# Earlier issue of the query projections and of the postponed-row gathers in the two attention steps, with the buffer counts rebalanced

A Trainium2 kernel in Tile, reviewed for correctness before it was run.

## The reference

~~~python
import numpy as np
import jax
import jax.numpy as jnp
def _softmax(x, axis=-1):
    return jax.nn.softmax(x, axis=axis)
def _gelu(x):
    return jax.nn.gelu(x, approximate=True)
def _silu(x):
    return jax.nn.silu(x)
def _sigmoid(x):
    return jax.nn.sigmoid(x)
def _layernorm(x, axis=-1, eps=1e-5):
    m = jnp.mean(x, axis=axis, keepdims=True)
    v = jnp.var(x, axis=axis, keepdims=True)
    return (x - m) / jnp.sqrt(v + eps)
def _scatter_add(tgt, idx, src, axis=0):
    return tgt.at[idx].add(src)
def _segment_sum(src, seg, n):
    return jax.ops.segment_sum(src, seg, n)
kernel_name = 'mk_adj_resnorm_d4_adj_256_1f9602'
def setup_inputs(seed: int = 0):
    np.random.seed(seed)
    _w = jnp.asarray
    def _rec_inputs():
        import jax
        import jax.numpy as jnp
        _gk = jax.random.key(seed)
        x = -0.0002928 + 1 * jax.random.normal(jax.random.fold_in(_gk, 1), (4096, 256), jnp.float32)
        _a = jax.random.bernoulli(jax.random.fold_in(_gk, 2), 0.00390625, (4096, 4096))
        _a = jnp.logical_or(_a, jnp.swapaxes(_a, -1, -2))
        _a = jnp.logical_or(_a, jnp.eye(4096, dtype=bool))
        _af = _a.astype(jnp.float32)
        adj = _af
        return x, adj
    x, adj = _rec_inputs()
    def _L0_gnn_setup():
        import jax, jax.numpy as jnp
        import numpy as np
        N = 16384
        D_IN = 256
        D_OUT = 256
        EDGE_P = 0.002
        key = jax.random.key(seed)
        k1, k2, k3 = jax.random.split(key, 3)
        x = jax.random.normal(k1, (N, D_IN), dtype=jnp.float32)
        adj = (jax.random.uniform(k2, (N, N), dtype=jnp.float32) < EDGE_P).astype(jnp.float32)
        W = jax.random.normal(k3, (2 * D_IN, D_OUT), dtype=jnp.float32) * (1.0 / np.sqrt(2 * D_IN))
        b = jnp.zeros((D_OUT,), dtype=jnp.float32)
        return {'x': x, 'adj': adj, 'W': W, 'b': b}
    _L0_gnn_all = _L0_gnn_setup()
    _L0_gnn_in = {k: v for k, v in _L0_gnn_all.items() if k in ('W', 'b', )}
    del _L0_gnn_all
    def _L1_gnn_setup():
        import jax, jax.numpy as jnp
        import numpy as np
        D_IN = 256
        D_ATTN = 64
        STEPS = 2
        TOP_P = 0.9
        TAU = 1.0
        LN_EPS = 1e-05
        N_NODES = 8192
        def _top_p_attention(X, W1, W2, W3):
            q = X @ W1.T @ W2.T
            k = X @ W3.T
            logits = q @ k.T / TAU
            probs = jax.nn.softmax(logits, axis=-1)
            idx = jnp.argsort(-probs, axis=-1)
            sp = jnp.take_along_axis(probs, idx, axis=-1)
            cs = jnp.cumsum(sp, axis=-1)
            keep_sorted = cs - sp < TOP_P
            rows = jnp.arange(probs.shape[0])[:, None]
            mask = jnp.zeros(probs.shape, dtype=bool).at[rows, idx].set(keep_sorted)
            A = probs * mask
            return A / jnp.maximum(A.sum(-1, keepdims=True), 1e-12)
        key = jax.random.key(seed)
        ks = jax.random.split(key, 8)
        N, d, da, steps = (N_NODES, D_IN, D_ATTN, STEPS)
        X = jax.random.normal(ks[0], (N, d), dtype=jnp.float32)
        S = jax.random.uniform(ks[1], (N, N), dtype=jnp.float32)
        W1 = jax.random.normal(ks[2], (da, d), dtype=jnp.float32) / np.sqrt(d)
        W2 = jax.random.normal(ks[3], (da, da), dtype=jnp.float32) / np.sqrt(da)
        W3 = jax.random.normal(ks[4], (da, d), dtype=jnp.float32) / np.sqrt(d)
        U1 = jax.random.normal(ks[5], (steps, d, d), dtype=jnp.float32) / np.sqrt(d)
        U2 = jax.random.normal(ks[6], (steps, d, d), dtype=jnp.float32) / np.sqrt(d)
        ln_g = jnp.ones((d,), dtype=jnp.float32)
        ln_b = jnp.zeros((d,), dtype=jnp.float32)
        return {'X': X, 'S': S, 'W1': W1, 'W2': W2, 'W3': W3, 'U1': U1, 'U2': U2, 'ln_g': ln_g, 'ln_b': ln_b}
    _L1_gnn_all = _L1_gnn_setup()
    _L1_gnn_in = {k: v for k, v in _L1_gnn_all.items() if k in ('W1', 'W2', 'W3', 'U1', 'U2', 'ln_g', 'ln_b', )}
    del _L1_gnn_all
    def _L2_gnn_setup():
        import jax, jax.numpy as jnp
        import numpy as np
        N = 8192
        D = 256
        OUT = 256
        AVG_DEG = 32
        key = jax.random.key(seed)
        k1, k2, k3, k4, k5 = jax.random.split(key, 5)
        node_features = jax.random.normal(k1, (N, D), dtype=jnp.float32)
        edge_features = jax.random.normal(k2, (N, N), dtype=jnp.float32)
        u = jax.random.uniform(k3, (N, N), dtype=jnp.float32)
        adj = jnp.where(u < AVG_DEG / N, 1.0, 0.0).astype(jnp.float32)
        stdv = 1.0 / np.sqrt(OUT)
        weight = jax.random.uniform(k4, (2 * D + 1, OUT), minval=-stdv, maxval=stdv, dtype=jnp.float32)
        bias = jax.random.uniform(k5, (OUT,), minval=-stdv, maxval=stdv, dtype=jnp.float32)
        return {'node_features': node_features, 'edge_features': edge_features, 'adj': adj, 'weight': weight, 'bias': bias}
    _L2_gnn_all = _L2_gnn_setup()
    _L2_gnn_in = {k: v for k, v in _L2_gnn_all.items() if k in ('weight', 'bias', )}
    del _L2_gnn_all
    def _L3_gnn_setup():
        import jax, jax.numpy as jnp
        import numpy as np
        N = 8192
        IN_DIM = 256
        OUT_DIM = 256
        key = jax.random.key(seed)
        k1, k2, k3, k4 = jax.random.split(key, 4)
        x = jax.random.normal(k1, (N, IN_DIM), dtype=jnp.float32)
        adj = jax.random.uniform(k2, (N, N), dtype=jnp.float32)
        bound = 1.0 / np.sqrt(IN_DIM)
        W = jax.random.uniform(k3, (IN_DIM, OUT_DIM), dtype=jnp.float32, minval=-bound, maxval=bound)
        b = jax.random.uniform(k4, (OUT_DIM,), dtype=jnp.float32, minval=-bound, maxval=bound)
        return {'x': x, 'adj': adj, 'W': W, 'b': b}
    _L3_gnn_all = _L3_gnn_setup()
    _L3_gnn_in = {k: v for k, v in _L3_gnn_all.items() if k in ('W', 'b', )}
    del _L3_gnn_all
    return {
        "x": x,
        "adj": adj,
        "L0_gnn_W": _L0_gnn_in["W"],
        "L0_gnn_b": _L0_gnn_in["b"],
        "L1_gnn_W1": _L1_gnn_in["W1"],
        "L1_gnn_W2": _L1_gnn_in["W2"],
        "L1_gnn_W3": _L1_gnn_in["W3"],
        "L1_gnn_U1": _L1_gnn_in["U1"],
        "L1_gnn_U2": _L1_gnn_in["U2"],
        "L1_gnn_ln_g": _L1_gnn_in["ln_g"],
        "L1_gnn_ln_b": _L1_gnn_in["ln_b"],
        "L2_gnn_weight": _L2_gnn_in["weight"],
        "L2_gnn_bias": _L2_gnn_in["bias"],
        "L3_gnn_W": _L3_gnn_in["W"],
        "L3_gnn_b": _L3_gnn_in["b"],
    }
def reference(x, adj, L0_gnn_W, L0_gnn_b, L1_gnn_W1, L1_gnn_W2, L1_gnn_W3, L1_gnn_U1, L1_gnn_U2, L1_gnn_ln_g, L1_gnn_ln_b, L2_gnn_weight, L2_gnn_bias, L3_gnn_W, L3_gnn_b):
    import jax
    import jax.numpy as jnp
    def _L0_gnn_ref(x, adj, W, b):
        import jax, jax.numpy as jnp
        import numpy as np
        N = 16384
        D_IN = 256
        D_OUT = 256
        EDGE_P = 0.002
        deg = jnp.sum(adj, axis=1, keepdims=True)
        agg = adj @ x / jnp.maximum(deg, 1.0)
        h = jnp.concatenate([x, agg], axis=-1)
        return jax.nn.relu(h @ W + b)
    def _L1_gnn_ref(X, S, W1, W2, W3, U1, U2, ln_g, ln_b):
        import jax, jax.numpy as jnp
        import numpy as np
        D_IN = 256
        D_ATTN = 64
        STEPS = 2
        TOP_P = 0.9
        TAU = 1.0
        LN_EPS = 1e-05
        N_NODES = 8192
        def _top_p_attention(X, W1, W2, W3):
            q = X @ W1.T @ W2.T
            k = X @ W3.T
            logits = q @ k.T / TAU
            probs = jax.nn.softmax(logits, axis=-1)
            idx = jnp.argsort(-probs, axis=-1)
            sp = jnp.take_along_axis(probs, idx, axis=-1)
            cs = jnp.cumsum(sp, axis=-1)
            keep_sorted = cs - sp < TOP_P
            rows = jnp.arange(probs.shape[0])[:, None]
            mask = jnp.zeros(probs.shape, dtype=bool).at[rows, idx].set(keep_sorted)
            A = probs * mask
            return A / jnp.maximum(A.sum(-1, keepdims=True), 1e-12)
        N = X.shape[0]
        R = S + jnp.eye(N, dtype=X.dtype)
        R = R / R.sum(-1, keepdims=True)
        Z = jnp.zeros_like(X)
        Xf = X
        Xa = X
        for n in range(STEPS):
            A = _top_p_attention(Xa, W1, W2, W3)
            Xf = R @ Xf
            Xa = A @ Xa
            Z = Z + Xf @ U1[n].T + Xa @ U2[n].T
        h = X + Z
        mu = h.mean(-1, keepdims=True)
        var = jnp.mean((h - mu) ** 2, axis=-1, keepdims=True)
        return (h - mu) / jnp.sqrt(var + LN_EPS) * ln_g + ln_b
    def _L2_gnn_ref(node_features, edge_features, adj, weight, bias):
        import jax, jax.numpy as jnp
        import numpy as np
        N = 8192
        D = 256
        OUT = 256
        AVG_DEG = 32
        neighbor_node_features = adj @ node_features
        neighbor_edge_features = jnp.einsum('ij,ji->i', adj, edge_features)[:, None]
        support = jnp.concatenate((node_features, neighbor_node_features, neighbor_edge_features), axis=1)
        return support @ weight + bias
    def _L3_gnn_ref(x, adj, W, b):
        import jax, jax.numpy as jnp
        import numpy as np
        N = 8192
        IN_DIM = 256
        OUT_DIM = 256
        n = adj.shape[0]
        A_hat = adj + jnp.eye(n, dtype=adj.dtype)
        degree = A_hat.sum(axis=1)
        d_inv_sqrt = degree ** (-0.5)
        A_norm = A_hat * d_inv_sqrt[:, None] * d_inv_sqrt[None, :]
        out = A_norm @ x
        out = out @ W + b
        return jax.nn.relu(out)
    x = _layernorm(x + _L0_gnn_ref(x, adj, L0_gnn_W, L0_gnn_b), axis=-1)
    x = _layernorm(x + _L1_gnn_ref(x, adj, L1_gnn_W1, L1_gnn_W2, L1_gnn_W3, L1_gnn_U1, L1_gnn_U2, L1_gnn_ln_g, L1_gnn_ln_b), axis=-1)
    x = _layernorm(x + _L2_gnn_ref(x, adj, adj, L2_gnn_weight, L2_gnn_bias), axis=-1)
    x = _layernorm(x + _L3_gnn_ref(x, adj, L3_gnn_W, L3_gnn_b), axis=-1)
    return x
~~~

## The kernel before

This version passed the check below.

Parts that the change does not touch are left out, as marked.

~~~python
import math
from contextlib import ExitStack
import numpy as np
import concourse.bass as bass
import concourse.tile as tile
from concourse import mybir
from concourse.masks import make_identity
from concourse._compat import with_exitstack
F32 = mybir.dt.float32
I32 = mybir.dt.int32
U8 = mybir.dt.uint8
F32R = mybir.dt.float32r
AF = mybir.ActivationFunctionType
ALU = mybir.AluOpType
AX = mybir.AxisListType
PSUM = bass.MemoryType.PSUM
DRAM = bass.MemoryType.DRAM
P = 128
D = 256
DA = 64
STEPS = 2
TOP_P = 0.9
LN_EPS = 1e-5
UPPER = -4096
BITS_HI = 0x3F800001
ALL_BITS = 30
NG = 16
PROBES = 5
LATER = (1, 4)
KEPT = 16
MATCHES_LATER = 3
MATCHES = 1
PAD = 8 * MATCHES_LATER
AIM = 0.65
TINY = 1e-18
@with_exitstack
def gnn_stack(ctx, tc, x, adjt, adjn, w0, b0, w1, w2t, w3t, u1t, u2t, ln_g, ln_b, w2, b2, w3, b3, out):
    nc = tc.nc
    N = x.shape[0]
    NT = N // P
    LC = min(512, N)
    NLC = N // LC
    JP = min(8, NT)
    NJP = NT // JP
    J0 = min(4, NT)
    BITS_LO = int(np.array(0.09 / N, np.float32).view(np.int32))
    const = ctx.enter_context(tc.tile_pool(name="const", bufs=1))
    xpool = ctx.enter_context(tc.tile_pool(name="xpool", bufs=1))
    hpool = ctx.enter_context(tc.tile_pool(name="hpool", bufs=1))
    work = ctx.enter_context(tc.tile_pool(name="work", bufs=2))
    dram = ctx.enter_context(tc.tile_pool(name="dram", bufs=1, space=DRAM))
    ps_two = ctx.enter_context(tc.tile_pool(name="ps_two", bufs=1, space=PSUM))
    ps_acc = ctx.enter_context(tc.tile_pool(name="ps_acc", bufs=1, space=PSUM))
    ps_tr = ctx.enter_context(tc.tile_pool(name="ps_tr", bufs=2, space=PSUM))
    ps_lg = ctx.enter_context(tc.tile_pool(name="ps_lg", bufs=2, space=PSUM))
    mm_bank = ps_two.tile([P, 2, D], F32, name="mm_bank")
    acc_bank = ps_two.tile([P, 2, D], F32, name="acc_bank")
# ... lines 58 to 61 left out
    def load_bcast(pool, src, name):
        t = pool.tile([P, src.shape[0]], F32, name=name)
        nc.scalar.dma_start(t, src[None, :].to_broadcast([P, src.shape[0]]))
        return t
    keys = ExitStack()
    kS = keys.enter_context(tc.tile_pool(name="keys", bufs=1)).tile([P, N], F32R, name="kS")
    ident = const.tile([P, P], F32, name="ident")
    make_identity(nc, ident)
    ones_col = const.tile([P, 1], F32, name="ones_col")
    nc.vector.memset(ones_col, 1.0)
    mhalf = const.tile([P, 1], F32, name="mhalf")
    nc.vector.memset(mhalf, -0.5)
    rs = const.tile([P, NT], F32, name="rs")
    dinv = const.tile([P, NT], F32, name="dinv")
    nef = const.tile([P, NT], F32, name="nef")
    wq_sb = const.tile([P, 2, 2 * DA], F32, name="wq_sb")
    w3t_sb = const.tile([P, 2, 2 * DA], F32, name="w3t_sb")
    x1_d = dram.tile([N, D], F32, name="x1_d")
    x1b_d = dram.tile([N, D], F32, name="x1b_d")
    x2_d = dram.tile([N + P, D], F32, name="x2_d")
    x3_d = dram.tile([N, D], F32, name="x3_d")
    xa_d = dram.tile([N + P, D], F32, name="xa_d")
    xf_d = dram.tile([N, D], F32, name="xf_d")
    list_d = [dram.tile([N + P, 1], I32, name=f"list{n}_d") for n in range(STEPS)]
    h_d = dram.tile([N + P, D], F32, name="h_d")
    k_d = dram.tile([N + P, P], F32, name="k_d")
    def rows(t, it):
        return t[it * P : (it + 1) * P, :]
    def all_rows(t):
        return t.rearrange("(t p) d -> p t d", p=P)
    def load_w(pool, src, name):
        t = pool.tile([P, src.shape[0] // P, src.shape[1]], F32, name=name)
        nc.scalar.dma_start(t, src.rearrange("(c p) o -> p c o", p=P))
        return t
    def adj_piece(pool, src, it, c, tag, jp=JP, bufs=4):
        t = pool.tile([P, jp, P], F32R, tag=tag, name=f"{tag}_{it}_{c}", bufs=bufs)
        nc.gpsimd.dma_start(t, src[it, :, c * jp : (c + 1) * jp, :])
        return t
    def split(up, dst, src):
        nc.vector.tensor_scalar(up, src.bitcast(I32), UPPER, None, op0=ALU.bitwise_and)
        nc.scalar.copy(dst[:, :, :D], up.bitcast(F32))
        nc.vector.tensor_sub(dst[:, :, D:], src, up.bitcast(F32))
    def load_halves(scratch, src, queue):
        xh = hpool.tile([P, NT, 2 * D], F32R, tag="H", name="xh")
        W = J0 * D
        for c in range(NT // J0):
            s = slice(c * J0, (c + 1) * J0)
            t, up = (scratch[:, k * W : (k + 1) * W].rearrange("p (j d) -> p j d", d=D) for k in (c % 2, 2 + c % 2))
            if queue is None:
                t = src[:, s, :]
            else:
                queue.dma_start(t, all_rows(src)[:, s, :])
            split(up.bitcast(I32), xh[:, s, :], t)
        return xh
    def adj_matmul(pool, acc, it, halves, jp, each=None):
        for c in range(NT // jp):
# ... lines 118 to 123 left out
    def transposed(*srcs):
        n = 2 * len(srcs)
        ps = ps_tr.tile([P, 4, P], F32, tag="tr", name="tr")
# ... lines 127 to 129 left out
        t = work.tile([P, 4, P], F32, tag="xt", name="xt")
        nc.scalar.copy(t[:, :n, :], ps[:, :n, :])
        return t
    def ln_stats(t):
        st = work.tile([P, 6], F32, tag="bn6", name="bn6")
        nc.vector.bn_stats(st, t)
        mv = work.tile([P, 2], F32, tag="bn2", name="bn2")
        nc.vector.bn_aggr(mv, st)
        ve = work.tile([P, 1], F32, tag="ve", name="ve")
        nc.vector.tensor_scalar(ve, mv[:, 1:2], LN_EPS, None, op0=ALU.add)
        r = work.tile([P, 1], F32, tag="rstd", name="rstd")
        nc.gpsimd.tensor_tensor(r, ve, mhalf, op=ALU.pow)
        return mv, r
    def ln_apply(dst, t, stats):
        mv, r = stats
        nc.vector.tensor_scalar(dst, t, mv[:, 0:1], r, op0=ALU.subtract, op1=ALU.mult)
    def upper(ps):
        up = work.tile([P, P], I32, tag="upk", name="upk", bufs=1)
        nc.vector.tensor_scalar(up, ps.bitcast(I32), UPPER, None, op0=ALU.bitwise_and)
        return up.bitcast(F32)
    def make_keys(xt, dst):
        ps = half("mm")
# ... lines 152 to 156 left out
    with tc.tile_pool(name="l0", bufs=1) as l0, tc.tile_pool(name="l0w", bufs=2) as l0w:
        x0h = load_halves(l0.tile([P, 4 * J0 * D], F32, name="scratch"), x, nc.scalar)
# ... lines 159 to 161 left out
        w1_sb = l0.tile([DA, D], F32, name="w1_sb")
        nc.scalar.dma_start(w1_sb, w1)
        w2t_sb = l0.tile([DA, DA], F32, name="w2t_sb")
# ... lines 165 to 172 left out
        x1 = xpool.tile([P, NT, D], F32, tag="X", name="x1")
        def l0_main(it):
            acc = ps_acc.tile([P, 512], F32, tag=("acc", "nef")[it % 2], name="acc")
            W = J0 * P
            sums = l0w.tile([P, W], F32, tag="sums", name="sums")
            def partial(c, a):
# ... lines 179 to 184 left out
                if c + 1 == NJP:
                    for k in (W // 2, W // 4):
                        nc.vector.tensor_add(sums[:, :k], sums[:, :k], sums[:, k : 2 * k])
            adj_matmul(l0w, acc, it, lambda jt: x0h[:, jt, :], JP, partial)
            return acc, sums
        def l0_degrees(it, sums):
            pd = half("acc")
            nc.tensor.matmul(pd[:, 0:1], sums[:, :P], ones_col, start=True, stop=True)
            deg = pd[:, 0:1]
            rd = work.tile([P, 1], F32, tag="rdeg", name="rdeg")
            nc.vector.tensor_scalar(rd, deg, 1.0, None, op0=ALU.max)
            nc.vector.reciprocal(rd, rd)
            d1 = work.tile([P, 1], F32, tag="deg1", name="deg1")
            nc.vector.tensor_scalar(d1, deg, 1.0, None, op0=ALU.add)
            nc.vector.reciprocal(rs[:, it : it + 1], d1)
            nc.gpsimd.tensor_tensor(dinv[:, it : it + 1], d1, mhalf, op=ALU.pow)
            return rd
        def l0_agg(acc, rd):
            agg = l0w.tile([P, D], F32, tag="agg", name="agg")
            nc.scalar.activation(agg, acc[:, :D], AF.Copy, scale=rd)
            nc.vector.scalar_tensor_tensor(agg, acc[:, D:], rd, agg, op0=ALU.mult, op1=ALU.add)
            return agg
        def l0_end(it, agg):
            xi = l0w.tile([P, D], F32, tag="x0i", name="x0i")
# ... lines 209 to 213 left out
            t = l0w.tile([P, D], F32, tag="t", name="t")
# ... lines 215 to 217 left out
            x1b = l0w.tile([P, D], F32, tag="x1b", name="x1b")
            nc.vector.tensor_add(x1b, x1[:, it, :], lb_sb)
            nc.sync.dma_start(rows(x1_d, it), x1[:, it, :])
            nc.sync.dma_start(rows(x1b_d, it), x1b)
        def l0_keys(it):
# ... lines 223 to 233 left out
    with tc.tile_pool(name="l1", bufs=1, reuse_waits="tile") as l1:
        cur = {"late": False, "n": 0, "nef_done": False}
        FIRST = [[range(k * NT // 16, (k + 1) * NT // 16) for k in range(2)]]
        FIRST.append([range(5 * NT // 32, 8 * NT // 32), range(8 * NT // 32, 11 * NT // 32)])
        ones_sq = l1.tile([P, P], F32, name="ones_sq")
        nc.vector.memset(ones_sq, 1.0)
        before = l1.tile([P, P], F32, name="before")
        nc.gpsimd.affine_select(before, ones_sq, pattern=[[1, P]], compare_op=ALU.is_gt, fill=0.0, base=0,
                                channel_multiplier=-1)
        ident_r = l1.tile([P, P], F32R, name="ident_r")
        nc.vector.tensor_copy(ident_r, ident)
        upto = l1.tile([P, PAD], F32, name="upto")
        nc.gpsimd.iota(upto, pattern=[[1, PAD]], base=0, channel_multiplier=0, allow_small_or_imprecise_dtypes=True)
        spare = l1.tile([P, 1], F32, name="spare")
        nc.gpsimd.iota(spare, pattern=[[0, 1]], base=N, channel_multiplier=1, allow_small_or_imprecise_dtypes=True)
        spare0 = l1.tile([P, 1], F32, name="spare0")
        nc.vector.memset(spare0, 0.0)
        blank = l1.tile([P, NT], I32, name="blank")
# ... lines 252 to 254 left out
        def load_u(n):
            for name, src in (("u1", u1t), ("u2", u2t)):
                t = l1.tile([P, 2, D], F32, tag=name, name=name)
                nc.scalar.dma_start(t, src[n].rearrange("(c p) o -> p c o", p=P))
                cur[name] = t
        def query(xi):
            xt = transposed(xi)
            ps = half("mm")
            for c in range(2):
                nc.tensor.matmul(ps[:, :P], wq_sb[:, c, :], xt[:, c, :], start=(c == 0), stop=(c == 1))
            up = upper(ps[:, :P])
            q = [work.tile([P, P], F32R, tag=f"q{k}", name=f"q{k}") for k in range(2)]
            nc.scalar.copy(q[0], up)
            nc.vector.tensor_sub(q[1], ps[:, :P], up)
            return q
        def first_queries(src):
            qs = []
            for i in range(2):
                t = work.tile([P, D], F32, tag="h", name="xq")
                nc.sync.dma_start(t, rows(src, i))
                qs.append(query(t))
            return qs
        def logits_chunk(l, q, c):
            s = slice(c * LC, (c + 1) * LC)
            pl = ps_lg.tile([P, 512], F32, tag="lg", name="lg")
            for k in range(2):
                nc.tensor.matmul(pl[:, :LC], q[k], kS[:, s], start=(k == 0), stop=(k == 1))
            nc.scalar.copy(l[:, s], pl[:, :LC])
        def logits_in(l):
            nc.vector.memset(l[:, N:], -1.0)
            return l
        def small(tag, w=1, dt=F32, bufs=2):
            if cur["late"]:
                return cur["lw"].tile([P, w], dt, tag=tag, name=f"{tag}_l", bufs=2 if w == 1 else 1)
            return work.tile([P, w], dt, tag=tag, name=tag, bufs=bufs)
        GW = max(N // NG, 8)
# ... lines 291 to 294 left out
        NQ = 4
        QW = N // NQ
        spare_row = l1.tile([P, 4 * QW], U8, name="spare_row")
        no_e = spare_row[:, 4 * P : 4 * P + QW]
        def sparse(st):
            return cur["n"] == 0 and st["tile"] is not None
        def exp_rows(st):
            e = st["e"][:, :N]
            st["z"] = z = small("z")
            if sparse(st):
# ... lines 305 to 308 left out
                nc.vector.tensor_reduce(z, zq, axis=AX.X, op=ALU.add)
            else:
                nc.scalar.activation(e, e, AF.Exp, bias=st["m"], scale=1.0, accum_out=z)
            st["thr"] = small("thr")
# ... lines 313 to 324 left out
        def bracket(st):
# ... lines 326 to 333 left out
            for k in range(PROBES):
                if k == 0:
                    nc.vector.memset(pr[:, 0:1], (BITS_LO + BITS_HI) // 2)
                else:
                    a, b, c = small("pa"), small("pb"), small("pc")
                    nc.vector.tensor_sub(a, mass[id(hi)], thr)
# ... lines 340 to 353 left out
                nc.vector.copy_predicated(hi, f.to_broadcast([P, 2]), pr)
                yield
            st["base"] = mass[id(hi)]
            st["cand"] = cand = small("cand", 8 * ngr, bufs=1)
            for c in range(NQ):
                part = spare_row.bitcast(F32)[:, :QW]
                q = slice(c * QW, (c + 1) * QW)
                nc.vector.scalar_tensor_tensor(part, e[:, q], hi[:, 0:1].bitcast(F32), e[:, q], op0=ALU.is_lt, op1=ALU.mult)
                groups(part, cand[:, c * 8 * ngr // NQ : (c + 1) * 8 * ngr // NQ], ngr // NQ)
                yield
        def tops(st, rounds):
            cand = st["cand"]
            W = 8 * rounds
            st["top"] = top = small("top", W + 1)
            nc.vector.tensor_reduce(top[:, W:], cand.rearrange("p (g k) -> p g k", k=8)[:, :, 7], axis=AX.X, op=ALU.max)
            if sparse(st):
                st["at"] = small("cols", W, mybir.dt.uint32)
            for r in range(rounds):
                t8 = top[:, 8 * r : 8 * r + 8]
                nc.vector.max(t8, cand)
                if sparse(st):
                    nc.vector.max_index(st["at"][:, 8 * r : 8 * r + 8], t8, st["e"][:, :N])
                if r + 1 < rounds:
                    nc.vector.match_replace(cand, t8, cand, -3e38)
        def pick(st, rounds):
            top, thr, base = st["top"], st["thr"], st["base"]
            W = 8 * rounds
            cs = small("cs", W + 1)
            if base is None:
                nc.vector.memset(cs[:, 0:1], 0.0)
                te = small("te", W + 1)
                nc.scalar.activation(te, top, AF.Exp, bias=st["m"], scale=1.0)
            else:
                nc.vector.tensor_copy(cs[:, 0:1], base)
                te = top
            nc.vector.memset(cs[:, W:], 3e38)
            nc.vector.tensor_tensor_scan(cs[:, 1:W], te[:, : W - 1], te[:, : W - 1], cs[:, 0:1], op0=ALU.add, op1=ALU.max)
            under, part = small("under", W), small("part", W)
            count = small("count")
            nc.vector.tensor_scalar(under, cs[:, :W], thr, 0.0, op0=ALU.is_lt, op1=ALU.add, accum_out=count)
            nc.vector.scalar_tensor_tensor(part, cs[:, 1:], thr, under, op0=ALU.is_ge, op1=ALU.mult)
            st["t"] = t = small("t_thr")
            nc.vector.scalar_tensor_tensor(part, part, 1.0, te[:, :W], op0=ALU.mult, op1=ALU.mult, accum_out=t)
            st["left"] = left = small("left")
            nc.vector.tensor_scalar(part, te[:, :W], t, 0.0, op0=ALU.is_ge, op1=ALU.add, accum_out=left)
            nc.vector.tensor_sub(left, left, count)
            st["bad"] = bad = small("bad")
            nc.vector.tensor_tensor(bad, te[:, W - 1 : W], te[:, W:], op=ALU.max)
            nc.vector.tensor_tensor(bad, bad, t, op=ALU.is_ge)
            most = 0.0 if sparse(st) else 8.0 * (MATCHES if base is None else MATCHES_LATER)
            nc.vector.scalar_tensor_tensor(bad, left, most, bad, op0=ALU.is_gt, op1=ALU.max)
            if sparse(st):
# ... lines 406 to 417 left out
        def flag(st):
            pb = half("mm")
            later = st.get("later")
            if later is None:
                nc.tensor.matmul(pb[:1, 0:1], st["bad"], ones_col, start=True, stop=True)
                st["nb"] = small("nbad", 1, I32)[:1, :]
                nc.scalar.copy(st["nb"], pb[:1, :1])
                return
            nc.tensor.matmul(pb[:, 0:1], ones_sq, st["bad"], start=True, stop=True)
            nc.tensor.matmul(pb[:, 1:2], before, st["bad"], start=True, stop=True)
            sofar, slot = small("sofar"), small("slot")
            nc.vector.tensor_add(sofar, later["base"], pb[:, 0:1])
            at, ids = small("at", 1, I32, 4), small("ids", 1, I32, 4)
            nc.vector.scalar_tensor_tensor(slot, pb[:, 1:2], later["base"], spare, op0=ALU.add, op1=ALU.subtract)
            nc.vector.scalar_tensor_tensor(at, slot, st["bad"], spare, op0=ALU.mult, op1=ALU.add)
            nc.vector.tensor_scalar(ids, spare, float(st["tile"] * P - N), None, op0=ALU.add)
            later["base"] = sofar
            if st["tile"] == NT - 1:
                st["to"] = to = small("to_last", 1, I32, 1)
                nc.vector.scalar_tensor_tensor(to, st["bad"], float(P), ids, op0=ALU.mult, op1=ALU.add)
            nc.gpsimd.indirect_dma_start(
                out=list_d[cur["n"]], out_offset=bass.IndirectOffsetOnAxis(ap=at[:, 0:1], axis=0), in_=ids, in_offset=None)
        def bit_by_bit(st):
            e, thr, t = st["e"][:, :N], st["thr"], st["t"]
# ... lines 442 to 466 left out
        def settle(st, loop=False):
            e, t, left = st["e"], st["t"], st["left"]
            if loop:
                bit_by_bit(st)
            elif st.get("later") is None:
                v = nc.vector.value_load(st["nb"][0:1, 0:1])
                with tc.If(v > 0):
                    bit_by_bit(st)
            M = 8 * (MATCHES if st["base"] is None else MATCHES_LATER)
            if not loop:
                go, no, match = small("go", PAD)[:, :M], small("no", PAD)[:, :M], small("match", PAD)[:, :M]
                nc.vector.tensor_scalar(go, upto[:, :M], left, None, op0=ALU.is_lt)
                nc.vector.tensor_scalar(no, go, -1.0, None, op0=ALU.add)
                nc.vector.scalar_tensor_tensor(match, go, t, no, op0=ALU.mult, op1=ALU.add)
                for k in range(0, M, 8):
                    nc.vector.match_replace(st["e"], match[:, k : k + 8], st["e"], 0.0)
                    yield
            kq = small("kq", NQ)
            for c in range(NQ):
                q = slice(c * QW, (c + 1) * QW)
                nc.vector.scalar_tensor_tensor(e[:, q], e[:, q], t, e[:, q], op0=ALU.is_ge, op1=ALU.mult,
                                               accum_out=kq[:, c : c + 1])
# ... lines 489 to 491 left out
        def gather(st, k):
            st["G"][k] = g = cur["w"].tile([P, D], F32, tag="G", name="G", bufs=8)
            nc.gpsimd.indirect_dma_start(
                out=g, out_offset=None, in_=x1_d, in_offset=bass.IndirectOffsetOnAxis(ap=st["at"][:, k : k + 1], axis=0))
        GP = LC // P
        def neighbours(n, i, g, acc_r, pn, xf):
            JA = cur["adj_blocks"]
# ... lines 499 to 512 left out
        def r_acc(i):
            return ps_acc.tile([P, 512], F32, tag=("acc", "nef")[i % 2 if cur["nef_done"] else 0], name="acc_r", bufs=1)
        def r_end(i, acc_r, pn):
            xf_new = work.tile([P, D], F32, tag="xf_new", name="xf_new", bufs=1)
            nc.scalar.activation(xf_new, acc_r[:, :D], AF.Copy, scale=rs[:, i : i + 1])
            nc.vector.scalar_tensor_tensor(xf_new, acc_r[:, D:], rs[:, i : i + 1], xf_new, op0=ALU.mult, op1=ALU.add)
            if pn is not None:
                junk = spare_row.bitcast(F32)[:, :P]
                nc.vector.scalar_tensor_tensor(junk, pn[:, :P], 1.0, ident, op0=ALU.mult, op1=ALU.mult,
                                               accum_out=nef[:, i : i + 1])
            nc.sync.dma_start(rows(xf_d, i), xf_new)
        def r_product(n, i, xf):
            acc_r, pn = r_acc(i), None
            if n == 0:
                pn = ps_acc.tile([P, 512], F32, tag="nef", name="nef_ps", bufs=1)
# ... lines 528 to 530 left out
        def pieces(n, st, nxt, ops, rs_now=()):
            G = GP
# ... lines 533 to 539 left out
            if with_r:
                i, = rs_now
                acc_r, pn = r_acc(i), None
                if n == 0:
                    pn = ps_acc.tile([P, 512], F32, tag="nef", name="nef_ps", bufs=1)
            ats = {}
            def turn(g):
                ps = ps_tr.tile([P, 4, P], F32, tag="tr", name="at_ps")
                for j in range(G):
                    nc.tensor.transpose(ps[:, j, :], e[:, (g * G + j) * P : (g * G + j + 1) * P], ident)
                at = cur["w"].tile([P, G, P], F32, tag="at", name="at", bufs=2)
                ats[g] = at
                nc.scalar.copy(at[:, :G, :], ps[:, :G, :])
            if st is not None and not few:
                turn(0)
            for g in range(NLC):
                if nxt is not None:
                    logits_chunk(nxt["e"], nxt["q"], g)
                if few:
                    per = KEPT // NLC
                    for k in range(g * per, (g + 1) * per):
                        if k % 4 == 0:
                            dg = cur["w"].tile([P, 4, P], F32, tag="at", name="dg", bufs=2)
# ... lines 563 to 567 left out
                elif st is not None:
                    if g + 1 < NLC:
                        turn(g + 1)
                    for j in range(G):
                        jt = g * G + j
                        nc.tensor.matmul(acc_a, ats[g][:, j, :], cur["xa"][:, jt, :], start=(jt == 0),
                                         stop=(jt == NT - 1))
                if with_r:
# ... lines 576 to 581 left out
            else:
                xa_new = work.tile([P, D], F32, tag="xa_new", name="xa_new", bufs=1)
                nc.scalar.activation(xa_new, acc_a, AF.Copy, scale=st["sc"])
                if n + 1 < STEPS:
                    put(xa_d, st, xa_new)
                st["xa"] = xa_new
            if with_r:
                r_end(i, acc_r, pn)
        def put(dst, st, t):
            if "to" in st:
                nc.gpsimd.indirect_dma_start(
                    out=dst, out_offset=bass.IndirectOffsetOnAxis(ap=st["to"][:, 0:1], axis=0), in_=t, in_offset=None)
            else:
                nc.sync.dma_start(rows(dst, st["tile"]), t)
        def fetch(n, st):
            i = st["tile"]
            for key, src in (("xf", xf_d), ("res", h_d if n else x1_d), ("x1", x1b_d)):
                if n == 0 and (key == "x1" or key == "res" and i is not None):
                    continue
                if i is None:
                    st[key] = gathered(src, st, key)
                else:
                    st[key] = work.tile([P, D], F32, tag=key, name=key, bufs=1)
                    nc.sync.dma_start(st[key], rows(src, i))
            if n == 0 and i is not None:
                st["res"] = cur["xa"][:, i, :]
        def gathered(src, st, tag):
            t = work.tile([P, D], F32, tag=tag, name=tag, bufs=1)
            nc.gpsimd.indirect_dma_start(
                out=t, out_offset=None, in_=src[:N, :], in_offset=bass.IndirectOffsetOnAxis(ap=st["from"][:, 0:1], axis=0))
            return t
        def mix(n, st):
            xt = transposed(st["xf"], st["xa"])
            ps = half("mm")
            for c in range(4):
                u = cur["u1" if c < 2 else "u2"]
                nc.tensor.matmul(ps, xt[:, c, :], u[:, c % 2, :], start=(c == 0), stop=(c == 3))
            h = work.tile([P, D], F32, tag="h", name="h")
            nc.vector.tensor_add(h, ps, st["res"])
            if n + 1 < STEPS:
# ... lines 622 to 626 left out
                kt = work.tile([P, P], F32, tag="kt", name="kt", bufs=1)
                nc.scalar.copy(kt[:, :DA], up[:, :DA])
                nc.vector.tensor_sub(kt[:, DA:], ps[:, DA:P], up[:, DA:])
                put(k_d, st, kt)
            return h
        def after(n, st):
            def s1():
                st["h"] = mix(n, st)
            def s2():
                h = st["h"]
                mv, r = ln_stats(h)
                nc.vector.scalar_tensor_tensor(h, h, mv[:, 0:1], cur["g"], op0=ALU.subtract, op1=ALU.mult)
                nc.vector.scalar_tensor_tensor(h, h, r, st["x1"], op0=ALU.mult, op1=ALU.add)
                ln_apply(h, h, ln_stats(h))
                put(x2_d, st, h)
            return [s1] if n + 1 < STEPS else [s1, s2]
        def take_up(n, slots, e):
            st = {"tile": None, "e": logits_in(e)}
            st["to"] = to = small("to", 1, I32)
            nc.sync.dma_start(to, list_d[n][slots, :])
            st["from"] = fr = small("from", 1, I32)
            nc.vector.tensor_scalar(fr, to, float(N - 1), None, op0=ALU.min)
            q = query(gathered(xa_d if n else x1_d, st, "xf_new"))
            for c in range(NLC):
                logits_chunk(e, q, c)
            return st
        def put_off(n, k, e, later):
            base = work.tile([P, 1], F32, tag="base", name="base", bufs=2)
            nc.vector.tensor_scalar(base, later["base"], float((k + 1) * P), None, op0=ALU.max)
            later["base"] = base
            st = take_up(n, slice(k * P, (k + 1) * P), e)
            yield st
            if n == 0:
                peak_groups(st)
                exp_rows(st)
            else:
                peak(st)
                exp_rows(st)
                yield
                yield from bracket(st)
            tops(st, 8)
            pick(st, 8)
            flag(st)
            yield
            yield from settle(st)
        def left_over(n, e, later):
            count = work.tile([P, 1], I32, tag="count_l", name="count_l", bufs=1)
            nc.vector.tensor_scalar(count, later["base"], float(P - 1 - LATER[n] * P), 0.0, op0=ALU.add, op1=ALU.max)
            nc.vector.tensor_scalar(count, count, P.bit_length() - 1, None, op0=ALU.arith_shift_right)
            v = nc.values_load(count[0:1, 0:1], min_val=0, max_val=NT - LATER[n])
            with tc.For_i(0, v, 1) as k:
                cur["late"] = True
                st = take_up(n, bass.ds(k * P + LATER[n] * P, P), e)
                peak(st)
                exp_rows(st)
                st["t"], st["left"], st["base"] = small("t_thr"), small("left"), None
                for _ in settle(st, True):
                    pass
                pieces(n, st, None, {})
# ... lines 686 to 688 left out
        def run_step(n, es):
            later = {"base": spare0}
            tiles = {}
            last = []
            jobs = []
            def advance(job):
                cur["late"] = True
                st = next(job["stages"], "end")
                cur["late"] = False
                if st == "end":
                    return True
                if st is not None:
                    job["st"] = st
                return False
            def finish(job, last):
                while not advance(job):
                    pass
                ops = {}
# ... lines 707 to 710 left out
                cur["late"] = False
                return [[f] for f in after(n, job["st"])]
            starts = {min((k + 1) * NT // LATER[n] - 1, NT - 2): k for k in range(LATER[n])}
            for i in range(-2, NT):
                st = tiles.pop(i, None)
                cd = tiles.get(i + 1)
                nxt = None
                if i + 2 < NT:
                    q = cur["qs"][i + 2] if i < 0 else query(cur["xa"][:, i + 2, :])
                    nxt = {"tile": i + 2, "q": q, "e": logits_in(es[i % 2]), "later": later, "G": {}}
                    tiles[i + 2] = nxt
                if i + 1 == NT:
                    for fs in last:
                        for f in fs:
                            f()
                    last = []
                    left_over(n, es[NT % 2], later)
                ops = {}
                def at(g, f, *args):
                    ops.setdefault(g, []).append(lambda: f(*args))
                for g, fs in zip((1, 2), last):
                    for f in fs:
                        at(g, f)
                if cd is not None:
                    peak_groups(cd)
                    at(1, exp_rows, cd)
                for job in jobs:
                    at(1, advance, job)
                if cd is not None:
                    rounds = 8 if n else KEPT // 8
                    at(2, tops, cd, rounds)
                    at(2, pick, cd, rounds)
                    at(4, flag, cd)
                    if n == 0:
                        for k in range(8):
                            at(4 + k // 2, gather, cd, k)
                    else:
                        at(5, lambda cd: [None for _ in settle(cd)], cd)
                for job in jobs:
                    at(6, advance, job)
                if i + 1 == NT and n == 0:
                    cur["next"] = load_halves(es[1 - NT % 2], xf_d, nc.sync)
                if i < 0:
                    now = FIRST[n][i + 2]
                else:
                    now = [i + 2] if FIRST[n][1][-1] < i + 2 < NT else []
                pieces(n, st, nxt, ops, now)
                last = [[f] for f in after(n, st)] if st is not None else []
                if i in starts:
                    k = starts[i]
                    if len(jobs) > (i == NT - 2):
                        last = finish(jobs.pop(0), last)
                    e = es[NT % 2] if k + 1 == LATER[n] else es[2]
                    jobs.append({"stages": put_off(n, k, e, later)})
            if n == 0:
                for fs in last:
                    for f in fs:
                        f()
                last = []
                cur["late"] = True
                fetch(n, jobs[0]["st"])
                cur["late"] = False
                cur["nef_done"] = True
                for i in range(FIRST[1][0][0]):
                    r_product(1, i, cur["next"])
            for job in jobs:
                last = finish(job, last)
            for fs in last:
                for f in fs:
                    f()
        for n in range(STEPS):
            cur["n"] = n
            with tc.tile_pool(name=f"step{n}", bufs=2, reuse_waits="tile") as cur["w"], \
                    tc.tile_pool(name=f"late{n}", bufs=1, reuse_waits="tile") as cur["lw"]:
                es = [cur["w"].tile([P, N + PAD], F32, tag=f"e{k}", name="e", bufs=1) for k in range(2 + n)]
                cur["adj_bufs"], cur["adj_blocks"] = (3, GP) if n else (2, 2 * GP)
                if n == 0:
                    cur["xa"] = x1
                    cur["qs"] = [query(x1[:, i, :]) for i in range(2)]
                    cur["xf"] = load_halves(es[1], x1, None)
                else:
                    cur["g"] = load_bcast(cur["lw"], ln_g, "g_sb")
                    cur["qs"] = first_queries(xa_d)
                    k_rows = es[1][:, :N].rearrange("p (t d) -> p t d", d=P)
                    for c in range(NLC):
                        s = slice(c * GP, (c + 1) * GP)
                        nc.sync.dma_start(k_rows[:, s, :], all_rows(k_d[:N, :])[:, s, :])
                        ps = ps_tr.tile([P, 4, P], F32, tag="tr", name="kt_ps")
                        for j in range(GP):
                            nc.tensor.transpose(ps[:, j, :], k_rows[:, c * GP + j, :], ident)
                        k = kS[:, c * LC : (c + 1) * LC].rearrange("p (j d) -> p j d", d=P)
                        (nc.vector.tensor_copy if c % 2 else nc.scalar.copy)(k, ps[:, :GP, :])
                    cur["xf"] = cur.pop("next")
                    cur["xa"] = xa = xpool.tile([P, NT, D], F32, tag="X", name="xa")
                    for c in range(NJP):
                        s = slice(c * JP, (c + 1) * JP)
                        nc.scalar.dma_start(xa[:, s, :], all_rows(xa_d[:N, :])[:, s, :])
                load_u(n)
                run_step(n, es)
    keys.close()
    with tc.tile_pool(name="l23", bufs=1, reuse_waits="tile") as l23:
# ... lines 812 to 816 left out
        x2h = load_halves(l23.tile([P, 4 * J0 * D], F32, name="scratch"), x2_d[:N, :], nc.sync)
        yh = [pool.tile([P, NT // 2, 2 * D], F32R, tag="X", name=f"yh{k}") for k, pool in enumerate((xpool, l23))]
        dinv2 = l23.tile([P, NT], F32, name="dinv2")
        nc.vector.tensor_mul(dinv2, dinv, dinv)
        def main(it, halves):
            acc = ps_acc.tile([P, 512], F32, tag=("acc", "nef")[it % 2], name="acc")
            adj_matmul(l23, acc, it, halves, JP)
            return acc
        def l2_end(it, acc):
            nn = l23.tile([P, D], F32, tag="agg", name="agg", bufs=2)
            nc.scalar.copy(nn, acc[:, :D])
            nc.vector.tensor_add(nn, nn, acc[:, D:])
            xi = l23.tile([P, D], F32, tag="res", name="x2i", bufs=2)
# ... lines 830 to 835 left out
            t = l23.tile([P, D], F32, tag="t", name="t", bufs=2)
            nc.vector.scalar_tensor_tensor(t, w2e_sb, nef[:, it : it + 1], ps, op0=ALU.mult, op1=ALU.add)
            nc.vector.tensor_add(t, t, xi)
            x3 = l23.tile([P, D], F32, tag="h", name="x3", bufs=2)
            ln_apply(x3, t, ln_stats(t))
            nc.sync.dma_start(rows(x3_d, it), x3)
            y = l23.tile([P, 1, D], F32, tag="y", name="y", bufs=2)
            nc.vector.tensor_scalar(y[:, 0, :], x3, dinv[:, it : it + 1], None, op0=ALU.mult)
            up = l23.tile([P, 1, D], I32, tag="up", name="up", bufs=2)
            split(up, yh[2 * it // NT][:, it % (NT // 2), None, :], y)
        def l3_end(it, acc):
            x3 = l23.tile([P, D], F32, tag="res", name="x3i", bufs=2)
            nc.sync.dma_start(x3, rows(x3_d, it))
            a = l23.tile([P, D], F32, tag="agg", name="agg", bufs=2)
# ... lines 850 to 856 left out
            t = l23.tile([P, D], F32, tag="t", name="t", bufs=2)
            nc.vector.tensor_add(t, ps, b3_sb)
            nc.vector.scalar_tensor_tensor(t, t, 0.0, x3, op0=ALU.max, op1=ALU.add)
            o = l23.tile([P, D], F32, tag="h", name="o", bufs=2)
            ln_apply(o, t, ln_stats(t))
            nc.sync.dma_start(rows(out, it), o)
        for halves, end in ((lambda jt: x2h[:, jt, :], l2_end), (lambda jt: yh[2 * jt // NT][:, jt % (NT // 2), :], l3_end)):
            acc = None
            for it in range(NT):
# ... lines 866 to 870 left out
def kernel(x, adj, L0_gnn_W, L0_gnn_b, L1_gnn_W1, L1_gnn_W2, L1_gnn_W3, L1_gnn_U1, L1_gnn_U2,
# ... lines 872 to 898 left out
    for name, a in ins.items():
        a = np.ascontiguousarray(a)
        arrays[f"in_{name}"] = a
        args.append(nc.dram_tensor(f"in_{name}", a.shape, mybir.dt.from_np(a.dtype), kind="ExternalInput").ap())
    out = nc.dram_tensor("out", (n, D), F32, kind="ExternalOutput").ap()
    with tile.TileContext(nc) as tc:
        gnn_stack(tc, *args, out)
    r = run_bass_kernel_spmd(nc, [arrays], core_ids=[0])
    return r.results[0]["out"][::-1]
~~~

## The change

The change takes the query projection off the front of each tile's logits. The query of the tile after the coming one is computed inside the previous trip's `pieces` and kept in the `cur["qs"]` queue, with a third buffer for the query halves. A postponed-row job now starts its list read and row gather as soon as it is created, and projects and forms logits in later stages. Some short-lived scratch tiles drop to one buffer to pay for the space, and two quarter passes of `bracket` share a stage so that a job takes about as many trips as before.

~~~diff
--- before.py
+++ after.py
@@ -262,9 +262,9 @@
             ps = half("mm")
             for c in range(2):
                 nc.tensor.matmul(ps[:, :P], wq_sb[:, c, :], xt[:, c, :], start=(c == 0), stop=(c == 1))
             up = upper(ps[:, :P])
-            q = [work.tile([P, P], F32R, tag=f"q{k}", name=f"q{k}") for k in range(2)]
+            q = [work.tile([P, P], F32R, tag=f"q{k}", name=f"q{k}", bufs=3) for k in range(2)]
             nc.scalar.copy(q[0], up)
             nc.vector.tensor_sub(q[1], ps[:, :P], up)
             return q
         def first_queries(src):
@@ -359,9 +359,10 @@
                 part = spare_row.bitcast(F32)[:, :QW]
                 q = slice(c * QW, (c + 1) * QW)
                 nc.vector.scalar_tensor_tensor(part, e[:, q], hi[:, 0:1].bitcast(F32), e[:, q], op0=ALU.is_lt, op1=ALU.mult)
                 groups(part, cand[:, c * 8 * ngr // NQ : (c + 1) * 8 * ngr // NQ], ngr // NQ)
-                yield
+                if c > 0:
+                    yield
         def tops(st, rounds):
             cand = st["cand"]
             W = 8 * rounds
             st["top"] = top = small("top", W + 1)
@@ -377,9 +378,9 @@
                     nc.vector.match_replace(cand, t8, cand, -3e38)
         def pick(st, rounds):
             top, thr, base = st["top"], st["thr"], st["base"]
             W = 8 * rounds
-            cs = small("cs", W + 1)
+            cs = small("cs", W + 1, bufs=1)
             if base is None:
                 nc.vector.memset(cs[:, 0:1], 0.0)
                 te = small("te", W + 1)
                 nc.scalar.activation(te, top, AF.Exp, bias=st["m"], scale=1.0)
@@ -387,9 +388,9 @@
                 nc.vector.tensor_copy(cs[:, 0:1], base)
                 te = top
             nc.vector.memset(cs[:, W:], 3e38)
             nc.vector.tensor_tensor_scan(cs[:, 1:W], te[:, : W - 1], te[:, : W - 1], cs[:, 0:1], op0=ALU.add, op1=ALU.max)
-            under, part = small("under", W), small("part", W)
+            under, part = small("under", W, bufs=1), small("part", W, bufs=1)
             count = small("count")
             nc.vector.tensor_scalar(under, cs[:, :W], thr, 0.0, op0=ALU.is_lt, op1=ALU.add, accum_out=count)
             nc.vector.scalar_tensor_tensor(part, cs[:, 1:], thr, under, op0=ALU.is_ge, op1=ALU.mult)
             st["t"] = t = small("t_thr")
@@ -473,9 +474,9 @@
                 with tc.If(v > 0):
                     bit_by_bit(st)
             M = 8 * (MATCHES if st["base"] is None else MATCHES_LATER)
             if not loop:
-                go, no, match = small("go", PAD)[:, :M], small("no", PAD)[:, :M], small("match", PAD)[:, :M]
+                go, no, match = (small(k, PAD, bufs=1)[:, :M] for k in ("go", "no", "match"))
                 nc.vector.tensor_scalar(go, upto[:, :M], left, None, op0=ALU.is_lt)
                 nc.vector.tensor_scalar(no, go, -1.0, None, op0=ALU.add)
                 nc.vector.scalar_tensor_tensor(match, go, t, no, op0=ALU.mult, op1=ALU.add)
                 for k in range(0, M, 8):
@@ -639,23 +640,28 @@
                 nc.vector.scalar_tensor_tensor(h, h, r, st["x1"], op0=ALU.mult, op1=ALU.add)
                 ln_apply(h, h, ln_stats(h))
                 put(x2_d, st, h)
             return [s1] if n + 1 < STEPS else [s1, s2]
-        def take_up(n, slots, e):
+        def take_rows(n, slots, e):
             st = {"tile": None, "e": logits_in(e)}
             st["to"] = to = small("to", 1, I32)
             nc.sync.dma_start(to, list_d[n][slots, :])
             st["from"] = fr = small("from", 1, I32)
             nc.vector.tensor_scalar(fr, to, float(N - 1), None, op0=ALU.min)
-            q = query(gathered(xa_d if n else x1_d, st, "xf_new"))
+            return st, gathered(xa_d if n else x1_d, st, "xf_new")
+        def all_logits(st, q):
             for c in range(NLC):
-                logits_chunk(e, q, c)
-            return st
+                logits_chunk(st["e"], q, c)
         def put_off(n, k, e, later):
             base = work.tile([P, 1], F32, tag="base", name="base", bufs=2)
             nc.vector.tensor_scalar(base, later["base"], float((k + 1) * P), None, op0=ALU.max)
             later["base"] = base
-            st = take_up(n, slice(k * P, (k + 1) * P), e)
+            st, xg = take_rows(n, slice(k * P, (k + 1) * P), e)
+            yield
+            q = query(xg)
+            if n:
+                yield
+            all_logits(st, q)
             yield st
             if n == 0:
                 peak_groups(st)
                 exp_rows(st)
@@ -675,9 +681,10 @@
             nc.vector.tensor_scalar(count, count, P.bit_length() - 1, None, op0=ALU.arith_shift_right)
             v = nc.values_load(count[0:1, 0:1], min_val=0, max_val=NT - LATER[n])
             with tc.For_i(0, v, 1) as k:
                 cur["late"] = True
-                st = take_up(n, bass.ds(k * P + LATER[n] * P, P), e)
+                st, xg = take_rows(n, bass.ds(k * P + LATER[n] * P, P), e)
+                all_logits(st, query(xg))
                 peak(st)
                 exp_rows(st)
                 st["t"], st["left"], st["base"] = small("t_thr"), small("left"), None
                 for _ in settle(st, True):
@@ -715,10 +722,9 @@
                 st = tiles.pop(i, None)
                 cd = tiles.get(i + 1)
                 nxt = None
                 if i + 2 < NT:
-                    q = cur["qs"][i + 2] if i < 0 else query(cur["xa"][:, i + 2, :])
-                    nxt = {"tile": i + 2, "q": q, "e": logits_in(es[i % 2]), "later": later, "G": {}}
+                    nxt = {"tile": i + 2, "q": cur["qs"].pop(0), "e": logits_in(es[i % 2]), "later": later, "G": {}}
                     tiles[i + 2] = nxt
                 if i + 1 == NT:
                     for fs in last:
                         for f in fs:
@@ -747,8 +753,10 @@
                     else:
                         at(5, lambda cd: [None for _ in settle(cd)], cd)
                 for job in jobs:
                     at(6, advance, job)
+                if 0 < i + 2 < NT - 1:
+                    at(6, lambda i: cur["qs"].append(query(cur["xa"][:, i + 3, :])), i)
                 if i + 1 == NT and n == 0:
                     cur["next"] = load_halves(es[1 - NT % 2], xf_d, nc.sync)
                 if i < 0:
                     now = FIRST[n][i + 2]
@@ -761,8 +769,9 @@
                     if len(jobs) > (i == NT - 2):
                         last = finish(jobs.pop(0), last)
                     e = es[NT % 2] if k + 1 == LATER[n] else es[2]
                     jobs.append({"stages": put_off(n, k, e, later)})
+                    advance(jobs[-1])
             if n == 0:
                 for fs in last:
                     for f in fs:
                         f()
~~~

## The check

The check is the build for the chip, then a run in the instruction-level simulator with its race detector on. The run must end, and the outputs must be finite and agree with the reference within bounds. The ways it can end:

A. it passes
B. a data race: two accesses to the same memory (SBUF, PSUM or DRAM) that nothing orders, a PSUM bank conflict among them
C. a semaphore race: a wait that different increments can meet, or an increment or clear that is not ordered with a wait and can change what the wait sees
D. deadlock or hang: instructions wait on each other for ever, whether the build finds the cycle, the simulator stops, or the run times out
E. NaN or inf turns up in an output or on the way
F. wrong values: finite, but they differ from the reference by more than the check allows
G. a read of memory that was never written or still holds another tile's data, or an access out of bounds
H. the build refuses the kernel: no space, an operand or instruction that the hardware rules do not allow, or a check of the builder such as low-precision accumulation
I. the chip stops the program with an error

## The review, before the run

**Query queue.** `cur["qs"]` starts with tiles 0 and 1. Trip i pops tile i+2, for i = -2..29, which is 32 pops. The append runs for `0 < i + 2 < NT - 1`, so i = -1..28, adding tiles 2..31, which is 30 appends. With the two starters the count and the order match. NLC is 8, so slot 6 of `ops` exists. `x1` or `xa` is resident in full before the step.

**Query buffers.** The current tile's q, the next tile's q and, at n = 1, one job's q are live together. That is three, and `bufs=3` covers it.

**Space.** Two tags gain one 512-byte buffer each, so 1024 bytes per partition. Dropping one buffer of `cs` (65 words), `under` and `part` (64 each) and `go`, `no`, `match` (24 each) frees 1060 bytes, 1088 with each slot padded to 32. It should fit.

**Single-buffered scratch.** These tiles are written and consumed on Vector within one `pick` or `settle`. The next tile's copies wait for release, with no cycle.

**Bracket stages.** `if c > 0: yield` only merges two stages. The writes to `part` and `cand` stay ordered.

**Flags against the early list read.** A job made after trip 7 reads its list after `flag` of tile 8 and before that of tile 9, as before. The early `base` maximum does not change the trip count in `left_over`: a base of at most `LATER*P` gives (127 >> 7) = 0.

**Pad of e.** The last job and `left_over` share `es[NT % 2]`. Both set the pad to -1, and the loop path performs no `match_replace`, so the values survive.

**Tiles held across `left_over`.** This place deserves the least trust. `starts` creates the last job at i = NT-2 = 30 in both steps, and the new `advance(jobs[-1])` runs its first stage there. That stage calls `take_rows`, whose `gathered(..., "xf_new")` writes a `work` tile of tag `xf_new` with `bufs=1`. Its reader, `q = query(xg)`, runs only in slot 1 of trip 31.

At the start of trip 31, before `pieces`, `left_over` emits `with tc.For_i(0, v, 1) as k:`. Its body calls `take_rows` again and needs the same one-slot `xf_new`. The slot belongs to the job's `xg` until the transposes in the job's `query` have read it, and those come after the loop in the code.

The scheduler cannot move that query ahead of the loop. The loop's own `query` first-writes tiles of tags `tr`, `xt`, `q0` and `q1`, and the job's tiles of those tags follow in code order. So the loop's gather waits for the job's query, and the job's query waits for the loop. The runtime trip count may be zero, but the body is still built and needs its slot.

In the version before, the last job's first stage ran in slot 1 of trip 31, after the loop, so nothing held `xf_new` there.

Step 1 has a second instance. At i = 30 the test `len(jobs) > (i == NT - 2)` is 1 > 1, so job 2 stays live while job 3 starts. Both hold `to` and `from`, which `small` gives two slots each when late. The loop body needs a third of each. Job 2 gives `to` up only at `put(x2_d, st, h)`, and `from` only at its `fetch`, both after the loop. Formerly job 2 and the loop body used exactly two.

For the ordinary starts at i = 7, 15 and 23 there is no loop in between. The query in the next trip's slot 1 precedes that trip's `r_end`, so `xf_new` is free in time.

**Numerics, PSUM, DMA.** The arithmetic is unchanged, the banks are the same, and dependencies are tracked on tiles.

Chances: A 8%, B 1%, C 1%, D 82%, E 1%, F 1%, G 3%, H 3%, I 0%.

Forecast: D.

## The result

The version deadlocked.

~~~text
DeadlockException: Deadlock detected!
Tile x1_15862 (needed by I-15863, InstDMACopy from kernel.py::606) is waiting for a slot of tag 'x1' (without tag= or offset=, a tile's tag is its name) of pool 'work' (bufs=1); all of that tag's slots are held by x1_15629.
Tile u1_15106 (needed by I-15107, InstDMACopy from kernel.py::258) is waiting for a slot of tag 'u1' (without tag= or offset=, a tile's tag is its name) of pool 'l1' (bufs=1); all of that tag's slots are held by u1_3515.
Tile u2_15108 (needed by I-15109, InstDMACopy from kernel.py::258) is waiting for a slot of tag 'u2' (without tag= or offset=, a tile's tag is its name) of pool 'l1' (bufs=1); all of that tag's slots are held by u2_3517.
Tile G_14309 (needed by I-14312, InstDMACopy from kernel.py::495) is waiting for a slot of tag 'G' (without tag= or offset=, a tile's tag is its name) of pool 'step0' (bufs=8); all of that tag's slots are held by G_13843, G_13847, G_13853, G_13857, G_13865, G_13869, G_13875, G_13879.
Tile cs_15704 (needed by I-15705, InstMemset from kernel.py::384) is waiting for a slot of tag 'cs' (without tag= or offset=, a tile's tag is its name) of pool 'work' (bufs=1); all of that tag's slots are held by cs_15359.
Tile ids_16558 (needed by I-16561, InstTensorScalarPtr from kernel.py::434) is waiting for a slot of tag 'ids' (without tag= or offset=, a tile's tag is its name) of pool 'work' (bufs=4); all of that tag's slots are held by ids_15393, ids_15760, ids_16026, ids_16292.
Tile xf_new_13953 (needed by I-13936, BassTileLoopBlock from kernel.py::683) is waiting for a slot of tag 'xf_new' (without tag= or offset=, a tile's tag is its name) of pool 'work' (bufs=1); all of that tag's slots are held by xf_new_13893.
Tile acc_r_14602 (needed by I-14605, InstMatmult from kernel.py::506) is waiting for a slot of tag 'acc' of pool 'ps_acc' (bufs=1); all of that tag's slots are held by acc_r_14510.
Tile adjq_2_2_14623 (needed by I-14624, InstDMACopy from kernel.py::98) is waiting for a slot of tag 'adjq' of pool 'step0' (bufs=2); all of that tag's slots are held by adjq_2_0_14603, adjq_2_1_14613.
If the tiles on a line above must be live at the same time, raise bufs= for their tag or give some of them another tag.
  line 913, in kernel: with tile.TileContext(nc) as tc:
~~~

## The repair

A later version passed the same check. Against the failing version:

~~~diff
--- before.py
+++ after.py
@@ -747,36 +747,39 @@
                     at(2, tops, cd, rounds)
                     at(2, pick, cd, rounds)
                     at(4, flag, cd)
                     if n == 0:
                         for k in range(8):
                             at(4 + k // 2, gather, cd, k)
                     else:
                         at(5, lambda cd: [None for _ in settle(cd)], cd)
                 for job in jobs:
+                    if n and i + 1 == NT:
+                        at(4, advance, job)
                     at(6, advance, job)
                 if 0 < i + 2 < NT - 1:
                     at(6, lambda i: cur["qs"].append(query(cur["xa"][:, i + 3, :])), i)
                 if i + 1 == NT and n == 0:
                     cur["next"] = load_halves(es[1 - NT % 2], xf_d, nc.sync)
                 if i < 0:
                     now = FIRST[n][i + 2]
                 else:
                     now = [i + 2] if FIRST[n][1][-1] < i + 2 < NT else []
                 pieces(n, st, nxt, ops, now)
                 last = [[f] for f in after(n, st)] if st is not None else []
                 if i in starts:
                     k = starts[i]
                     if len(jobs) > (i == NT - 2):
                         last = finish(jobs.pop(0), last)
                     e = es[NT % 2] if k + 1 == LATER[n] else es[2]
                     jobs.append({"stages": put_off(n, k, e, later)})
-                    advance(jobs[-1])
+                    if i < NT - 2:
+                        advance(jobs[-1])
             if n == 0:
                 for fs in last:
                     for f in fs:
                         f()
                 last = []
                 cur["late"] = True
                 fetch(n, jobs[0]["st"])
                 cur["late"] = False
                 cur["nef_done"] = True
~~~

## Which parts matter

Each of these was run through the same check:

- only the part of the repair at lines 756 to 756 (from `at(6, advance, job)`) of the failing version: deadlocked, as before
- only the part of the repair at lines 773 to 773 (from `advance(jobs[-1])`) of the failing version: passed the check

## Why

**The lines at fault.** The change added `advance(jobs[-1])` straight after `jobs.append(...)`. The first stage of `put_off` now runs `take_rows`, whose `gathered(xa_d if n else x1_d, st, "xf_new")` writes a tile of tag `xf_new`. Its pool `work` gives that tag one slot.

**Code order.** NT is 32. With `LATER = (1, 4)`, step 0 has one start, `min(31, 30)`, so its only job is created at the end of trip i = 30.

1. End of trip 30: `advance(jobs[-1])` writes the job's `xg`, tag `xf_new`. This is the holder.
2. Start of trip 31: `left_over` emits `with tc.For_i(0, v, 1) as k:` (line 683). Its body calls `take_rows` and needs `xf_new`. This is the waiter.
3. Trip 31, slot 1 of `ops`: the job's next stage runs `q = query(xg)`, the only reader of the holder.

**The message.** It reports `xf_new_13953 (needed by I-13936, BassTileLoopBlock from kernel.py::683)` waiting for the slot held by `xf_new_13893`. Both numbers lie between `u1_3515` and `u1_15106`, the tiles of the two `load_u` calls, so this is step 0. The holder can be counted out. `now` is empty in trips 30 and 31, because i + 2 < NT fails, so `r_end` writes no `xf_new` there. The last one before the loop is the job's.

**Why it never clears.** The loop waits for the slot, which is free only after the transposes of the job's `query`. That query first-writes tiles of tags `tr`, `xt`, `q0` and `q1`. The loop body's own `query` first-writes the same tags earlier in the code, so the job's come after the loop's. The loop waits for the job's query and the query waits for the loop. The run-time trip count does not matter, because the block needs its slot when it is built. Before the change the job's first stage ran in slot 1 of trip 31, after the loop.

The other waits printed (`x1`, `u1`, `u2`, `G`, `cs`, `ids`, `acc_r`, `adjq`) concern higher-numbered tiles. The guard alone removes all of them, so none of them is a separate fault; they read as work piled up behind the loop. In particular `cs`, lowered to one buffer by the change, is not the cause: it keeps one buffer in the passing version.

**The repair.** `if i < NT - 2:` before `advance(jobs[-1])` is the whole cure, and alone it passed. It keeps the last job from taking any slot until `left_over` has been emitted. This removes the cycle itself. In step 0 the only start is trip 30, so the early gather goes away there. In step 1 it stays for the starts at 7, 15 and 23.

The added `at(4, advance, job)` under `if n and i + 1 == NT:` gives jobs one more stage in the last trip of step 1. Alone it deadlocked as before, so it does not cure the fault.

**Not settled.** The tool prints slot waits but not the ordering from the job's query back to the loop; that half is read from the code. In step 1 the same early stage would hold `xf_new` across that step's loop, and would make three users of the two-slot `to` and `from`. The message lists neither. Whether step 1 would deadlock by itself was not run, nor was `bufs=2` for `xf_new`.

## On a chip

The build raises `DeadlockException` at `with tile.TileContext(nc) as tc:`, so no program exists that a chip could run. The checker is not being over-strict, since in the code's order a loop that runs at all would overwrite the one slot while the job's rows in it are still unread. This rests on the tool message and the code.

## The review in hindsight

The review was right in letter and in place. The deciding step was to follow the new `advance(jobs[-1])` to the one start in each step that has the loop between the write and its read: "This place deserves the least trust. `starts` creates the last job at i = NT-2 = 30 in both steps". It then placed the write, the loop and the reader in code order. It also closed the escape route by noting that the loop's own `query` uses the same tags first, so the scheduler cannot run the job's query ahead of the loop as the code stands. Clearing the starts at 7, 15 and 23 agrees with the repair, which keeps the early stage there.

One part goes further than the result shows. The "second instance" over `to` and `from` in step 1 is sound counting from the code. The message names only the `xf_new` wait at the loop, in step 0, and no run isolates step 1.

## What to carry to other kernels

When a change starts a stage of a job earlier, list every tile that stage writes and a later stage still reads, and look for a loop block that now falls between the write and the read. If the loop body needs the same tag of the same pool, count its slots plus those already held against the tag's `bufs`, even when the trip count may be zero at run time. Then check whether the delayed reader can run ahead of the loop: it cannot if it first-writes tags that the loop body writes first in code order. In a long deadlock report, look for the loop block among the waiters, since many of the other lines may only be work queued behind it.
